# A change to a kernel

A Trainium2 kernel in raw Bass. Each change is traced through the code before it is run; then its result is given, and at the end why.

## The inputs

From the reference program:

~~~python
kernel_name = 'mk_conv_preact_d2_conv_nchw512_6231d8'
~~~

The reference program's inputs, by name, type and shape:

~~~text
x: float32 [16, 512, 32, 32]
L0_conv_q_w: float32 [512, 512]
L0_conv_kv_w: float32 [1024, 512]
L0_conv_dw_w: float32 [512, 1, 3, 3]
L0_conv_dw_b: float32 [512]
L0_conv_bn_gamma: float32 [512]
L0_conv_bn_beta: float32 [512]
L0_conv_bn_mean: float32 [512]
L0_conv_bn_var: float32 [512]
L0_conv_pw_w: float32 [512, 512, 1, 1]
L0_conv_pw_b: float32 [512]
L0_conv_proj_w: float32 [512, 512]
L0_conv_proj_b: float32 [512]
L0_conv_enh1_w: float32 [512, 512]
L0_conv_enh1_b: float32 [512]
L0_conv_enh2_w: float32 [512, 512]
L0_conv_enh2_b: float32 [512]
L1_conv_bias: float32 [512]
L1_conv_up_filter: float32 [12]
L1_conv_down_filter: float32 [12]
~~~

## The kernel

This version passes the check below. Parts that the changes do not touch are left out, as marked.

~~~python
from contextlib import ExitStack
import concourse.bass as bass
from concourse import mybir
F32 = mybir.dt.float32
F32R = mybir.dt.float32r
I32 = mybir.dt.int32
U32 = mybir.dt.uint32
ALU = mybir.AluOpType
ACT = mybir.ActivationFunctionType
AX = mybir.AxisListType
P = 128
B, C, H, W = 16, 512, 32, 32
N = H * W
CT = C // P
NT = N // P
HALF = 512
HEADS, POOL = 8, 7
AG = POOL * POOL
PAIR = 2 * AG
AGS = HEADS * AG
HD = C // HEADS
SCALE = float(HD) ** -0.5
GROUP = C // 32
GN_EPS, BN_EPS = 1e-5, 1e-5
SLOPE, CLAMP, ROOT2 = 0.2, 256.0, 2.0 ** 0.5
TAPS = 12
FILT = TAPS + 32
WIN = [(i * H // POOL, -(-(i + 1) * H // POOL)) for i in range(POOL)]
MR, MC = 4, 8
PHASES = (2 * H + TAPS - 2) // 2
WH, WW = MR + 5, MC + 5
WIN_N = WH * WW
PT_N = 4 * MR * MC
ROWS, COLS = range(0, PHASES, MR), range(0, PHASES, MC)
PADH = 5 + ROWS[-1] + MR
SPANS = [(max(0, n - 5), max(0, 5 - n), min(W, n + MC) - max(0, n - 5)) for n in COLS]
PATCHES = [(m, n) for m in ROWS for n in COLS]
ITEMS = len(PATCHES) // 2
STEPS = 2 * ITEMS
RING = 4
CHAIN_BEFORE, CHAIN_IMAGE = 36, 77
PCHAIN_BEFORE, PCHAIN_IMAGE = 24, 27
STAT1_AT, NORM1_AT, PAD1_AT = 1, 2, 8
BN_AT, ROWS_AT, STAT_AT, NORM_AT, XN_AT = 4, 12, 17, 18, 24
MIX_AT, PW_AT, TURN_AT = 27, 42, 47
NORM_PARTS = 6
PX_BANKS = (0, 4, 5, 2)
BANK_ROWS = HALF // W
SECTION_OF = [0 if m - 5 + WH <= BANK_ROWS else 1 if m - 5 < BANK_ROWS else 2 for m, n in PATCHES]
SECTION_PATCHES = [[p for p in range(len(PATCHES)) if SECTION_OF[p] == z] for z in range(3)]
SECTION_ROWS = [(max(0, PATCHES[ps[0]][0] - 5), min(H, PATCHES[ps[-1]][0] - 5 + WH)) for ps in SECTION_PATCHES]
Z_AT = {ITEMS * pair + SECTION_PATCHES[z][-1] // 2 + 2: (pair, z) for pair in range(2) for z in range(3)}
Z_LAST = (1, 2)
def z_bank(pair, z, c):
    return 2 * ((3 * pair + z) % 2) + c
def down_part(p):
    z = SECTION_OF[p]
    k0, l0, first = PATCHES[p][0] - 5, PATCHES[p][1] - 5, SECTION_ROWS[z][0]
    k_lo, k_hi, l_lo, l_hi = max(0, k0), min(H, k0 + WH), max(0, l0), min(W, l0 + WW)
    return (z, slice(k_lo - first, k_hi - first), slice(l_lo, l_hi),
            slice(k_lo - k0, k_hi - k0), slice(l_lo - l0, l_hi - l0))
def build(nc, x, wq, wk, wvT, pwT, projT, proj, w1T, w2T, dw_w, dw_b, bn_g, bn_b, bn_m, bn_v, pw_b,
          proj_b, enh1_b, enh2_b, bias, up_f, down_f, out, agent_dram, filt_dram):
    with ExitStack() as ctx:
        def sb(name, shape, dt=F32):
            return ctx.enter_context(nc.sbuf_tensor(name, shape, dt))
        def overlay(name, shape):
            with nc.sbuf_tensor(name, shape, F32) as full:
                pass
            return full, sb(name + "_r", shape, F32R)
        def sem(name):
            return ctx.enter_context(nc.semaphore(name))
# ... lines 73 to 85 left out
        xn, xn_r = overlay("xn", [P, CT, N])
# ... lines 87 to 93 left out
        MIX = AGS + 4 * CT * AG
# ... lines 95 to 100 left out
        def part(start, *shape, of=reg_a):
            n = 1
            for k in shape:
                n *= k
            names = "abcd"[:len(shape)]
            return of[:, start:start + n].rearrange(f"p ({' '.join(names)}) -> p {' '.join(names)}",
                                                       **dict(zip(names, shape)))
# ... lines 108 to 112 left out
        BAND_N = PADH * WW
        XPAD = CT * len(COLS) * BAND_N
        xpad_run = part(0, CT, len(COLS), BAND_N)
        xpad = part(0, CT, len(COLS), BAND_N).rearrange("p t n (h w) -> p t n h w", w=WW)
        LOW = 2 * len(COLS) * BAND_N
# ... lines 118 to 127 left out
        kmax_run, ksum_run = reg_y[:, 0:AGS], reg_y[:, AGS:2 * AGS]
        qp = reg_y[:, 2 * AGS:6 * AGS].rearrange("p (s a) -> p s a", s=4)
        g_q_lo = reg_y_r[:, 6 * AGS:(6 + CT) * AGS].rearrange("p (t a) -> p t a", t=CT)
        YPT = RING * HALF
        rowsum = reg_y[:, YPT:YPT + CT * POOL * W].rearrange("p (t i w) -> p t i w", t=CT, i=POOL)
        CPAD = YPT + CT * POOL * W
        cpad = reg_y[:, CPAD:CPAD + CT * (POOL + 2) ** 2].rearrange("p (t i j) -> p t i j", t=CT, i=POOL + 2)
        PWT = CPAD + CT * (POOL + 2) ** 2
# ... lines 136 to 138 left out
        ATI = PWT + CT * C
        at_in = reg_y[0:PAIR, ATI:ATI + CT * P].rearrange("p (t d) -> p t d", t=HEADS // 2)
        kmax = sb("kmax", [PAIR, HEADS // 2])
        ones = sb("ones", [P, 1])
        krec = sb("krec", [PAIR, HEADS // 2])
# ... lines 144 to 155 left out
        psum = ctx.enter_context(nc.psum_tensor("psum", [P, 8, HALF], F32))
# ... lines 157 to 171 left out
        xn_ready, pool_ready, conv_ready = sem("xn_ready"), sem("pool_ready"), sem("conv_ready")
# ... lines 173 to 178 left out
        x_high, x_low = sem("x_high"), sem("x_low")
# ... lines 180 to 182 left out
        ksub_ready, kexp_ready, ksum_run_ready, ksum_made = sem("ksub_ready"), sem("kexp_ready"), sem("ksum_run_ready"), sem("ksum_made")
        xT_made = sem("xT_made")
        xT_ready = [sem("xT_ready_act"), sem("xT_ready_dve")]
        krec_ready = sem("krec_ready")
        sq_made, qsub_ready, qexp_ready, qrec_ready, qp_ready = (
            sem("sq_made"), sem("qsub_ready"), sem("qexp_ready"), sem("qrec_ready"), sem("qp_ready"))
        px_made, px_ready, agg_made, agg_ready = sem("px_made"), sem("px_ready"), sem("agg_made"), sem("agg_ready")
        f_made, f_ready, m_made, m_ready = sem("f_made"), sem("f_ready"), sem("m_made"), sem("m_ready")
# ... lines 191 to 201 left out
        def tiles(w):
            return w.rearrange("(t p) n -> p t n", p=P)
        def cols(v):
            return v.rearrange("(t p) -> p t", p=P)
        def row(v):
            return v.rearrange("(a n) -> a n", a=1)
        def token_tile(nt):
            start = 2 * P * (nt // 2) + nt % 2
            return slice(start, start + 2 * P - 1, 2)
        def carry(eng, mine):
            k = carried[mine] % 8
            carried[mine] += 1
            eng.tensor_tensor(idle[mine][:, k:k + 1], ident[:, 0:1], ident[:, 1:2], ALU.mult)
        def ring(n, k):
            return x_ring[n % 3][:, k, :].rearrange("p (t s) -> p t s", t=CT)
        def flat(ap):
            return ap.rearrange("p t n -> p (t n)")
        @block.sync
        def _(sp):
            def load_x(i, first=False):
                for t in range(CT):
                    sp.dma_start(xin[:, t, :], x[i].rearrange("(t p) n -> t p n", p=P)[t])\
                        .then_inc(x_first[t] if first else x_loaded, 16)
            def load_pw():
                sp.dma_start(w_pwT, tiles(pwT)).then_inc(pw_load, 16)
            def mix_bounce(i):
                sp.wait_ge(mix_ready, i + 1)
                sp.dma_start(agent_dram[1].rearrange("(a c) -> a c", a=AG), mix_out).then_inc(mix_stored, 16)
                sp.wait_ge(mix_stored, 16 * i + 16)
                sp.dma_start(mix_in.rearrange("p t i j -> p t (i j)"),
                             agent_dram[1].rearrange("(t p a) -> p t a", t=CT, p=P)).then_inc(mix_loaded, 16)
            def agent_bounce(i, first=False):
                sp.wait_ge(pwo_ready, i + 1)
                sp.dma_start(agent_dram[0].rearrange("(t p a) -> p t a", t=CT, p=P), pwo).then_inc(at_stored, 16)
                sp.wait_ge(at_stored, 16 * i + 16)
                if not first:
                    sp.wait_ge(at_turned, i)
                for hh in range(2):
                    src = agent_dram[0].rearrange("(t h i d) -> h i t d", t=HEADS // 2, h=2, i=AG)[hh]
                    sp.dma_start(at_in[AG * hh:AG * hh + AG, :, HD * hh:HD * hh + HD], src).then_inc(at_loaded, 16)
            def store(b, pair, half):
                sp.wait_ge(z_ready, 12 * b + 6 * pair + (4 if half == 0 else 6))
                for c in range(2):
                    t = 2 * pair + c
                    sp.dma_start(out[b].rearrange("(t p) n -> t p n", p=P)[t, :, HALF * half:HALF * half + HALF],
                                 x2[:, t, HALF * half:HALF * half + HALF]).then_inc(x2_moved, 16)
# ... lines 248 to 263 left out
            def image(b, ahead):
                sp.wait_ge(sq_made, NT * (b + 1))
                for pair in range(2):
                    sp.dma_start(xwin[WIN_N + pair:WIN_N + pair + 1].rearrange("p k (j c) -> p (k j) c", j=2),
                                 bass.AP(tensor=bias.tensor, offset=2 * P * pair, ap=[[0, 2 * RING], [1, 2 * P]]))\
                        .then_inc(bias_load, 16)
                if ahead:
                    sp.wait_ge(x2_ready, 8 * b + 8)
                    load_x(b + 1)
                    load_pw()
                store(b, 0, 0)
                store(b, 0, 1)
                if ahead:
                    mix_bounce(b + 1)
                store(b, 1, 0)
                if ahead:
                    agent_bounce(b + 1)
                store(b, 1, 1)
# ... lines 282 to 286 left out
        def _(pool):
            links = [0]
            def link(ins, base, carried=True):
                links[0] += 1
                ins.then_inc(pchain, 1)
                pool.wait_ge(pchain, base + links[0])
                if not carried:
                    carry(pool, 0)
# ... lines 295 to 351 left out
            def image(b, ahead):
                links[0] = 0
                base = PCHAIN_BEFORE + PCHAIN_IMAGE * b
                for n in range(NT):
                    pool.wait_ge(qrec_ready, NT * b + n + 1)
                    e = qp[:, n % 4, :].rearrange("p (h a) -> p h a", h=HEADS)
                    r = qsum[:, n % 2, :].rearrange("p (h o) -> p h o", o=1).broadcast_to([P, HEADS, AG])
                    pool.tensor_tensor(e, e, r, ALU.mult).then_inc(qp_ready, 1)
                    if n == NT - 1:
                        pool.wait_ge(kexp_ready, NT * b + NT)
                        for k in range(1, NT):
                            ins = pool.tensor_tensor(ksum_run, pT[:, 0, :] if k == 1 else ksum_run, pT[:, k, :], ALU.add)
                            if k < NT - 1:
                                link(ins, base)
                        ins.then_inc(ksum_run_ready, 1)
                def border(t):
                    pool.memset(xpad_run[:, t, :, 0:5 * WW], 0.0)
                    pool.memset(xpad_run[:, t, :, (5 + H) * WW:BAND_N], 0.0)
                    pool.memset(xpad[:, t, 0, 5:5 + H, 0:SPANS[0][1]], 0.0)
                    pool.memset(xpad[:, t, len(COLS) - 1, 5:5 + H, SPANS[-1][2]:WW], 0.0).then_inc(border_ready, 1)
                pool.wait_ge(agg_made, b + 1)
                carry(pool, 0)
                border(0)
                border(1)
                for i in range(8):
                    nh, f = i // 4, i % 4
                    cs = slice(HALF * nh, HALF * nh + HALF)
                    pool.wait_ge(h1_full, 8 * b + i + 1)
                    pool.tensor_tensor(h1_lo[:, f, cs], h1_tmp[:, i % 2, :], h1_hi[:, f, cs].bitcast(F32), ALU.subtract)\
                        .then_inc(h1_low, 1)
                pool.wait_ge(x2_ready, NT * b + NT)
                carry(pool, 0)
                border(2)
                border(3)
                if ahead:
                    agent_conv(b + 1, base)
                if ahead:
                    assert links[0] == PCHAIN_IMAGE, ("PCHAIN_IMAGE", links[0])
            with pool.Fori(0, B - 1, 1) as b:
                image(b, True)
            image(B - 1, False)
        @block.scalar
        def _(act):
            def copy(out_, in_, scale=1.0):
                return act.activation(out_, in_, ACT.Copy, scale=scale)
            def norm_x(i, t):
                act.wait_ge(norm_ready, i + 1)
                act.activation(xn[:, t, :], xin[:, t, :], ACT.Identity, scale=rstd[0][:, t:t + 1],
                               bias=shift[0][:, t:t + 1]).then_inc(xn_ready, 1)
            def turn_agents(i):
                act.wait_ge(at_turned, i + 1)
                copy(at_bd, psum[:, 1, 0:AGS].rearrange("p (t a) -> p t a", a=PAIR), SCALE).then_inc(at_ready, 1)
            def g_copy(i, g):
                act.wait_ge(g_made, 8 * i + g + 1)
                copy((g_k_hi if g < CT else g_q_hi)[:, g % CT, :], psum[:, 4 + g % 4, 0:AGS]).then_inc(g_high, 1)
            act.dma_start(tapw[:], dw_w.rearrange("(t p) k -> p t k", p=P)).then_inc(par_load, 16)
            for j, v in enumerate((dw_b, bn_g, bn_b, bn_m, bn_v, pw_b, enh1_b, proj_b)):
                act.dma_start(par[:, j, :], cols(v)).then_inc(par_load, 16)
            for dst, src, loaded in ((pw_in, proj, p1_load), (p1_in, w1T, p1_load), (w_pwT, pwT, pw_load), (w_k[:], wk, kq_load),
                                     (w_q[:], wq, kq_load), (w_vT[:], wvT, v_load), (w_projT[:], projT, proj_load),
                                     (w2_in, w2T, w2_load)):
                act.dma_start(dst, tiles(src)).then_inc(loaded, 16)
            for t in range(CT):
                norm_x(0, t)
            turn_agents(0)
            for g in range(8):
                g_copy(0, g)
            def image(b, ahead):
                def xT_copy(n):
                    act.wait_ge(xT_made, NT * b + n + 1)
                    copy(xT[:, n, :], psum[:, 4, :]).then_inc(xT_ready[0], 1)
                def sT_copy(n):
                    act.wait_ge(sk_made, NT * b + n + 1)
                    copy(pT[:, n, :], psum[:, n % 2, 0:AGS]).then_inc(sT_ready, 1)
                def x_split(n):
                    if n == 0:
                        act.wait_ge(xn_ready, CT * (b + 1))
                    if n >= 3:
                        act.wait_ge(sq_made, NT * b + n - 2)
                    copy(ring(n, 0), xn[:, :, token_tile(n)]).then_inc(x_high, 1)
                def k_exp(n):
                    act.wait_ge(ksub_ready, NT * b + n + 1)
                    act.activation(pT[:, n, :], pT[:, n, :], ACT.Exp).then_inc(kexp_ready, 1)
                def q_exp(n):
                    act.wait_ge(qsub_ready, NT * b + n + 1)
                    act.activation(qp[:, n % 4, :], qp[:, n % 4, :], ACT.Exp).then_inc(qexp_ready, 1)
                def px_copy(t):
                    act.wait_ge(px_made, 4 * b + t + 1)
                    copy(pxT[:, t, :], psum[:, PX_BANKS[t], 0:AGS]).then_inc(px_ready, 1)
                def qT_copy(n):
                    act.wait_ge(qT_made, NT * b + n + 1)
                    copy(qT_hi[0:PAIR, n], psum[0:PAIR, 6, :].rearrange("p (t n) -> p t n", t=4))\
                        .then_inc(qT_ready[0], 1)
                x_split(0)
                for n in range(NT):
                    if n + 1 < NT:
                        x_split(n + 1)
                    sT_copy(n)
                    if n % 2 == 0:
                        xT_copy(n)
                    if n:
                        q_exp(n - 1)
                    if n >= 3 and n % 2:
                        qT_copy(n - 3)
                q_exp(7)
                k_exp(0)
# ... lines 458 to 461 left out
                for t in range(4):
                    px_copy(t)
                act.wait_ge(krec_ready, b + 1)
                for t in range(4):
                    act.wait_ge(f_made, 4 * b + t + 1)
                    copy(f_hi[:, t, :], psum[0:PAIR, 4 + t, :], krec[:, t:t + 1]).then_inc(f_ready, 1)
                for t in range(1, 4):
                    act.wait_ge(m_made, 4 * b + t + 1)
                    copy(m_hi[:, t, :], psum[0:PAIR, t, :], krec[:, t:t + 1]).then_inc(m_high, 1)
                for i in range(8):
                    nh, f = i // 4, i % 4
# ... lines 473 to 475 left out
                def pad(t, n):
                    c0, at, cn = SPANS[n]
                    act.activation(xpad[:, t, n, 5:5 + H, at:at + cn],
                                   x2[:, t, :].rearrange("p (h w) -> p h w", h=H)[:, :, c0:c0 + cn],
                                   ACT.Identity, scale=rstd[1][:, t:t + 1], bias=shift[1][:, t:t + 1])\
                        .then_inc(xpad_ready[0], 1)
# ... lines 482 to 484 left out
                def win_copy(s):
                    act.wait_ge(win_made, STEPS * b + s + 1)
                    copy(xwin[0:WIN_N, s % RING, :], psum[0:WIN_N, 4 + s % 2, :]).then_inc(win_ready, 1)
                def relu(s):
                    act.wait_ge(up_made, STEPS * b + s + 1)
                    act.activation(ypt[:, s % RING, :], psum[:, 6 + s % 2, :], ACT.Relu, scale=1.0 - SLOPE)\
                        .then_inc(relu_ready, 1)
# ... lines 492 to 500 left out
                        if s == PAD1_AT:
                            act.wait_ge(norm1_ready, 2 * b + 2)
                        pad(2, s - PAD1_AT)
                    if ahead:
                        if XN_AT <= s < XN_AT + CT:
                            norm_x(b + 1, s - XN_AT)
                        if s == TURN_AT:
                            turn_agents(b + 1)
                if ahead:
                    for g in range(8):
                        g_copy(b + 1, g)
            act.wait_ge(v_b1, 1)
            with act.Fori(0, B - 1, 1) as b:
                image(b, True)
            image(B - 1, False)
        @block.vector
        def _(dve):
            links = [0]
            def link(ins, base, carried=True):
                links[0] += 1
                ins.then_inc(chain, 1)
                dve.wait_ge(chain, base + links[0])
                if not carried:
                    carry(dve, 1)
            def rsqrt(v, y, base, part=None):
                a, c = nt1[:, 0:v.shape[1]], nt2[:, 0:v.shape[1]]
                if part in (None, 0):
                    link(dve.tensor_scalar(a.bitcast(U32), v.bitcast(U32), 1, None, ALU.logical_shift_right), base)
                    link(dve.tensor_scalar(y.bitcast(I32), a.bitcast(I32), -1.0, float(0x5F3759DF), ALU.mult, ALU.add), base)
                    link(dve.tensor_scalar(v, v, -0.5, None, ALU.mult), base)
                for step in range(1, 4):
                    if part in (None, step):
                        link(dve.tensor_tensor(a, y, v, ALU.mult), base)
                        link(dve.tensor_tensor(c, a, y, ALU.mult), base)
                        link(dve.scalar_tensor_tensor(y, c, 1.5, y, ALU.add, ALU.mult), base)
            def bn_stats(src, t, half):
                return dve.bn_stats(bns[:, t, half, :], src[:, t, HALF * half:HALF * half + HALF])
            def channel_stats(tiles_, base, ready):
                for t in tiles_:
                    ins = dve.bn_aggr(stat[:, t, :], bns[:, t])
                ts = slice(tiles_[0], tiles_[-1] + 1)
                link(ins, base)
                link(dve.tensor_tensor(nt1[:, 0:len(tiles_)], stat[:, ts, 0], stat[:, ts, 0], ALU.mult), base)
                dve.tensor_tensor(stat[:, ts, 1], stat[:, ts, 1], nt1[:, 0:len(tiles_)], ALU.add).then_inc(ready, 1)
            def group_norm(made, i, bank, which, tiles_, base, ready, part=None):
                n = len(tiles_)
                ts = slice(tiles_[0], tiles_[-1] + 1)
                if part in (None, 0):
# ... lines 549 to 552 left out
                    link(dve.tensor_tensor(nt1[:, 0:n], gs[:, ts, 0], gs[:, ts, 0], ALU.mult), base)
                    link(dve.scalar_tensor_tensor(nv[:, 0:n], gs[:, ts, 1], GN_EPS, nt1[:, 0:n], ALU.add, ALU.subtract), base)
                if part is None:
                    rsqrt(nv[:, 0:n], rstd[which][:, ts], base)
# ... lines 557 to 561 left out
            def pool_rows(i_img, i):
                r0, r1 = WIN[i]
                src = xin[:].rearrange("p t (h w) -> p t w h", h=H)[:, :, :, r0:r1]
                return dve.tensor_reduce(rowsum[:, :, i, :], src, AX.X, ALU.add)
            def pool_cols(j):
                c0, c1 = WIN[j]
                return dve.tensor_reduce(pooled.rearrange("p t i j -> p (t i) j")[:, :, j:j + 1],
                                         rowsum.rearrange("p t i w -> p (t i) w")[:, :, c0:c1], AX.X, ALU.add)
            def mix_copy(i, bank):
                dve.wait_ge(mix_made, i + 1)
                dve.tensor_copy(mix_out, psum[0:AG, bank, :]).then_inc(mix_ready, 1)
            def pwo_copy(i, bank, first=False):
                dve.wait_ge(pw_ready, i + 1)
                if not first:
                    dve.wait_ge(at_loaded, 32 * i)
                dve.tensor_tensor(pwo, psum[:, bank, 0:CT * AG].rearrange("p (t a) -> p t a", t=CT),
                                  par[:, 5, :].rearrange("p (t o) -> p t o", o=1).broadcast_to([P, CT, AG]), ALU.add)\
                    .then_inc(pwo_ready, 1)
            def g_rest(i, g):
                dve.wait_ge(g_high, 8 * i + g + 1)
                hi, lo = (g_k_hi, g_k_lo) if g < CT else (g_q_hi, g_q_lo)
                dve.tensor_tensor(lo[:, g % CT, :], psum[:, 4 + g % 4, 0:AGS], hi[:, g % CT, :].bitcast(F32), ALU.subtract)\
                    .then_inc(g_low, 1)
            dve.wait_ge(pool_setup, 1)
            for t in range(CT):
                dve.wait_ge(x_first[t], 16)
                for half in range(2):
                    ins = bn_stats(xin, t, half)
# ... lines 590 to 601 left out
            link(dve.tensor_tensor(ny, ny, par[:, 1, :], ALU.mult), 0)
            link(dve.tensor_tensor(nt1, par[:, 0, :], par[:, 3, :], ALU.subtract), 0)
            link(dve.tensor_tensor(nt1, nt1, ny, ALU.mult), 0)
            link(dve.tensor_tensor(tapb[:], nt1, par[:, 2, :], ALU.add), 0)
# ... lines 606 to 620 left out
            dve.wait_ge(row_load, 16)
            dve.wait_ge(x2_moved, 16)
            dve.tensor_tensor(m_bias[0:AG, :], m_bias[0:AG, :], x2[0:AG, 0, 0:C], ALU.add).then_inc(v_bias, 1)
            pwo_copy(0, 5, first=True)
            dve.wait_ge(pe_dn, 1)
            dve.tensor_copy(op_dn[:].rearrange("p a b -> p (a b)"), psum[:, 6, 0:WIN_N]).then_inc(v_dn, 1)
            dve.wait_ge(w2_load, 16)
            link(dve.tensor_copy(flat(w_2T_hl[:, 0]), flat(w2_in)), 0)
            dve.tensor_tensor(flat(w_2T_hl[:, 1]), flat(w2_in), flat(w_2T_hl[:, 0]).bitcast(F32), ALU.subtract).then_inc(w_split, 1)
            for g in range(8):
                g_rest(0, g)
            assert links[0] == CHAIN_BEFORE, ("CHAIN_BEFORE", links[0])
            def image(b, ahead):
                links[0] = 0
                base = CHAIN_BEFORE + CHAIN_IMAGE * b
                def k_max(n):
                    dve.wait_ge(sT_ready, NT * b + n + 1)
                    ins = dve.tensor_tensor(kmax_run, pT[:, 0, :] if n == 1 else kmax_run, pT[:, n, :], ALU.max)
                    if n < NT - 1:
                        link(ins, base)
                    else:
                        ins.then_inc(kmax_run_ready, 1)
                def k_max_end():
                    dve.wait_ge(kmax_turned, b + 1)
                    dve.tensor_reduce(kmax[:], psum[0:PAIR, 0, :].rearrange("p (t n) -> p t n", t=4), AX.X, ALU.max)\
                        .then_inc(kmax_ready, 1)
                def k_sub(n):
                    if n == 0:
                        dve.wait_ge(kmax_spread, b + 1)
                    dve.tensor_tensor(pT[:, n, :], pT[:, n, :], psum[:, 1, 0:AGS], ALU.subtract).then_inc(ksub_ready, 1)
                def xT_copy(n):
                    dve.wait_ge(xT_made, NT * b + n + 1)
                    dve.tensor_copy(xT[:, n, :], psum[:, 5, :]).then_inc(xT_ready[1], 1)
                def q_sub(n):
                    dve.wait_ge(sq_made, NT * b + n + 1)
                    s = psum[:, 2 + n % 2, 0:AGS].rearrange("p (h a) -> p h a", h=HEADS)
                    link(dve.tensor_reduce(qmax[:, n % 2, :].rearrange("p (h o) -> p h o", o=1), s, AX.X, ALU.max), base)
                    dve.tensor_tensor(qp[:, n % 4, :].rearrange("p (h a) -> p h a", h=HEADS), s,
                                      qmax[:, n % 2, :].rearrange("p (h o) -> p h o", o=1).broadcast_to([P, HEADS, AG]),
                                      ALU.subtract).then_inc(qsub_ready, 1)
                def q_sum(n):
                    dve.wait_ge(qexp_ready, NT * b + n + 1)
                    if n >= 2:
                        dve.wait_ge(qp_ready, NT * b + n - 1)
                    link(dve.tensor_reduce(qsum[:, n % 2, :].rearrange("p (h o) -> p h o", o=1),
                                           qp[:, n % 4, :].rearrange("p (h a) -> p h a", h=HEADS), AX.X, ALU.add), base)
                    dve.reciprocal(qsum[:, n % 2, :], qsum[:, n % 2, :]).then_inc(qrec_ready, 1)
                def qT_rest(n):
                    hi, src = qT_hi[0:PAIR, n], psum[0:PAIR, 6 + n % 2, :].rearrange("p (t n) -> p t n", t=4)
                    if n % 2:
                        dve.wait_ge(qT_made, NT * b + n + 1)
                        dve.tensor_copy(hi, src).then_inc(qT_ready[1], 1)
                    dve.wait_ge(qT_ready[n % 2], 4 * b + n // 2 + 1)
                    dve.tensor_tensor(qT_lo[0:PAIR, n], src, hi.bitcast(F32), ALU.subtract).then_inc(qT_low, 1)
                def x_rest(n):
                    dve.wait_ge(x_high, NT * b + n + 1)
                    dve.tensor_tensor(ring(n, 1), xn[:, :, token_tile(n)], ring(n, 0).bitcast(F32), ALU.subtract)\
                        .then_inc(x_low, 1)
                x_rest(0)
                for n in range(NT):
                    if n + 1 < NT:
                        x_rest(n + 1)
                    if n:
                        k_max(n)
                    if n % 2:
                        xT_copy(n)
                    if n == NT - 1:
                        q_sub(6)
                        k_max_end()
                        q_sum(5)
                    elif n:
                        q_sub(n - 1)
                        if n > 1:
                            q_sum(n - 2)
                    if n == 3:
                        dve.wait_ge(x2_moved, 16 + 16 * 8 * b)
                    if n >= 3:
                        qT_rest(n - 3)
                q_sub(7)
                k_sub(0)
                k_sub(1)
                q_sum(6)
                q_sum(7)
                qT_rest(5)
                k_sub(2)
                k_sub(3)
                qT_rest(6)
                for n in range(4, NT):
                    k_sub(n)
                qT_rest(7)
                dve.wait_ge(ksum_made, b + 1)
                dve.reciprocal(krec[:], psum[0:PAIR, 1, 0:CT]).then_inc(krec_ready, 1)
                dve.wait_ge(agg_made, b + 1)
                for hh in range(2):
                    r, c = slice(HD * hh, HD * hh + HD), slice(AG * hh, AG * hh + AG)
                    ins = dve.tensor_copy(agg[r, :, c], psum[r, 0, 0:AGS].rearrange("p (t a) -> p t a", a=PAIR)[:, :, c])
                ins.then_inc(agg_ready, 1)
                dve.wait_ge(krec_ready, b + 1)
                def rest(low, high, src, t, ready, n):
                    dve.wait_ge(ready, n)
                    return dve.scalar_tensor_tensor(low[:, t, :], src, krec[:, t:t + 1], high[:, t, :].bitcast(F32),
                                                    ALU.mult, ALU.subtract)
                for t in range(4):
                    rest(f_lo, f_hi, psum[0:PAIR, 4 + t, :], t, f_ready, 4 * b + t + 1).then_inc(f_low, 1)
                dve.wait_ge(m_made, 4 * b + 1)
                link(dve.scalar_tensor_tensor(m_tmp, psum[0:PAIR, 0, :], krec[:, 0:1], m_bias[:], ALU.mult, ALU.add), base)
                link(dve.tensor_copy(m_hi[:, 0, :], m_tmp), base)
                link(dve.tensor_tensor(m_lo[:, 0, :], m_tmp, m_hi[:, 0, :].bitcast(F32), ALU.subtract), base, carried=False)
                def h1_again(i):
                    dve.wait_ge(h1_ready, 8 * b + i + 1)
                    if i >= 2:
                        dve.wait_ge(h1_low, 8 * b + i - 1)
                    dve.tensor_scalar(h1_tmp[:, i % 2, :], psum[:, (4 + i) % 8, :], b1p[:, i % 4:i % 4 + 1], 0.0,
                                      ALU.add, ALU.max).then_inc(h1_full, 1)
# ... lines 735 to 738 left out
                def pad(t, n):
                    c0, at, cn = SPANS[n]
                    dve.tensor_scalar(xpad[:, t, n, 5:5 + H, at:at + cn],
                                      x2[:, t, :].rearrange("p (h w) -> p h w", h=H)[:, :, c0:c0 + cn],
                                      rstd[1][:, t:t + 1], shift[1][:, t:t + 1], ALU.mult, ALU.add)\
                        .then_inc(xpad_ready[1], 1)
# ... lines 745 to 762 left out
                def leaky(s):
                    dve.wait_ge(relu_ready, STEPS * b + s + 1)
                    y = ypt[:, s % RING, :]
                    dve.scalar_tensor_tensor(y, psum[:, 6 + s % 2, :], SLOPE, y, ALU.mult, ALU.add).then_inc(up_read, 1)
                def clamp(s):
                    dve.wait_ge(up_read, STEPS * b + s + 1)
                    y = ypt[:, s % RING, :]
                    dve.tensor_scalar(y, y, CLAMP / ROOT2, -CLAMP / ROOT2, ALU.min, ALU.max).then_inc(y_ready, 1)
                def z_add(pair, z):
                    dve.wait_ge(z_made, 6 * b + 3 * pair + z + 1)
                    if z:
                        dve.wait_ge(z_ready, 12 * b + 6 * pair + 2 * z)
                    r0, r1 = SECTION_ROWS[z]
                    for c in range(2):
                        xs = x2[:, 2 * pair + c, W * r0:W * r1]
                        dve.tensor_tensor(xs, psum[:, z_bank(pair, z, c), 0:W * (r1 - r0)], xs, ALU.add).then_inc(z_ready, 1)
# ... lines 779 to 804 left out
                            ins.then_inc(pool_ready, 1)
                    if 0 <= s - NORM_AT < NORM_PARTS:
                        group_norm(gstat_ready, b + 1, 2, 0, range(CT), base, norm_ready, s - NORM_AT)
                    if s == MIX_AT + 1:
                        mix_copy(b + 1, 0)
                    if s == PW_AT + 1:
                        pwo_copy(b + 1, 0)
                z_add(*Z_LAST)
                if ahead:
                    for g in range(8):
                        g_rest(b + 1, g)
                    assert links[0] == CHAIN_IMAGE, ("CHAIN_IMAGE", links[0])
            with dve.Fori(0, B - 1, 1) as b:
                image(b, True)
            image(B - 1, False)
        @block.tensor
        def _(pe):
            def mm(out_, lhsT, rhs, start, stop, **kw):
                return pe.matmul(out_, lhsT, rhs, start=start, stop=stop, **kw)
            def mm3(out_, a_hi, a_lo, b_hi, b_lo, first, last):
                mm(out_, a_hi, b_lo, first, False)
                mm(out_, a_lo, b_hi, False, False)
                return mm(out_, a_hi, b_hi, False, last)
            def group_stats(i, bank, tiles_, ready, made):
                pe.wait_ge(ready, i + 1)
                ts = slice(tiles_[0], tiles_[-1] + 1)
                mm(psum[:, bank, 0:2 * len(tiles_)], gmean[:], stat[:, ts, :].rearrange("p t s -> p (t s)"), True, True)\
                    .then_inc(made, 1)
            def mix(i, bank):
                pe.wait_ge(pn_ready, i + 1)
                for t in range(CT):
                    ins = mm(psum[0:AG, bank, P * t:P * t + P], pooled[:, t].rearrange("p i j -> p (i j)"), ident[:],
                             True, True)
                ins.then_inc(mix_made, 1)
            def pointwise(i, bank):
                pe.wait_ge(pw_load, 16 * (i + 1))
                pe.wait_ge(conv_ready, i + 1)
                for o in range(CT):
                    for k in range(CT):
                        ins = mm(psum[:, bank, AG * o:AG * o + AG], w_pwT[:, k, P * o:P * o + P],
                                 conv[:, k].rearrange("p i j -> p (i j)"), k == 0, k == CT - 1)
                ins.then_inc(pw_ready, 1)
            def turn_agents(i):
                pe.wait_ge(at_loaded, 32 * (i + 1))
                for t in range(HEADS // 2):
                    ins = pe.transpose(psum[:, 1, PAIR * t:PAIR * t + PAIR], at_in[:, t, :], ident[0:PAIR, 0:PAIR])
                ins.then_inc(at_turned, 1)
            def fold_agents(i, prior):
                pe.wait_ge(at_ready, i + 1)
                for g in range(8):
                    prior(g)
                    w = w_k if g < CT else w_q
                    for t in range(HEADS // 2):
                        ins = mm(psum[:, 4 + g % 4, PAIR * t:PAIR * t + PAIR], w[:, t, P * (g % CT):P * (g % CT) + P],
                                 at_bd[:, t, :], True, True)
                    ins.then_inc(g_made, 1)
# ... lines 861 to 881 left out
            def first_prior(g):
                if g == 1:
                    pe.wait_ge(pwo_ready, 1)
                if g == 2:
                    pe.wait_ge(v_dn, 1)
                if g == 3:
                    pe.wait_ge(mix_ready, 1)
                if g >= 4:
                    pe.wait_ge(g_low, g - 3)
# ... lines 891 to 895 left out
            def image(b, ahead):
                def k_scores(n):
                    if n >= 2:
                        pe.wait_ge(sT_ready, NT * b + n - 1)
                    pe.wait_ge(x_low, NT * b + n + 1)
                    for k in range(CT):
                        ins = mm3(psum[:, n % 2, 0:AGS], ring(n, 0)[:, k, :], ring(n, 1)[:, k, :],
                                  g_k_hi[:, k, :], g_k_lo[:, k, :], k == 0, k == CT - 1)
                    ins.then_inc(sk_made, 1)
                def turn_max():
                    pe.wait_ge(kmax_run_ready, b + 1)
                    for t in range(4):
                        ins = pe.transpose(psum[0:PAIR, 0, P * t:P * t + P], kmax_run[:, PAIR * t:PAIR * t + PAIR], ident[:])
                    ins.then_inc(kmax_turned, 1)
                def spread_max():
                    pe.wait_ge(kmax_ready, b + 1)
                    for t in range(4):
                        ins = mm(psum[:, 1, PAIR * t:PAIR * t + PAIR], kmax[:, t:t + 1].broadcast_to([PAIR, P]),
                                 ident[0:PAIR, 0:PAIR], True, True)
                    ins.then_inc(kmax_spread, 1)
                def turn_x(n):
                    if n >= 2:
                        pe.wait_ge(xT_ready[n % 2], 4 * b + n // 2)
                    for k in range(CT):
                        ins = pe.transpose(psum[:, 4 + n % 2, P * k:P * k + P], xn[:, k, token_tile(n)], ident[:])
                    ins.then_inc(xT_made, 1)
                def q_scores(n):
                    if n >= 2:
                        pe.wait_ge(qsub_ready, NT * b + n - 1)
                    for k in range(CT):
                        ins = mm3(psum[:, 2 + n % 2, 0:AGS], ring(n, 0)[:, k, :], ring(n, 1)[:, k, :],
                                  g_q_hi[:, k, :], g_q_lo[:, k, :], k == 0, k == CT - 1)
                    ins.then_inc(sq_made, 1)
                def aggregate_x(n):
                    pe.wait_ge(kexp_ready, NT * b + n + 1)
                    if n == 0:
                        for j in range(2):
                            pe.wait_ge(xT_ready[j], 4 * b + 4)
                        pe.wait_ge(qsub_ready, NT * b + NT - 1)
                    for t in range(CT):
                        ins = mm(psum[:, PX_BANKS[t], 0:AGS], xT[:, n, P * t:P * t + P], pT[:, n, :], n == 0, n == NT - 1)
                        if n == NT - 1:
                            ins.then_inc(px_made, 1)
                def turn_q(n):
                    pe.wait_ge(qp_ready, NT * b + n + 1)
                    if n >= 2:
                        pe.wait_ge(qT_low, NT * b + n - 1)
                    for t in range(4):
                        ins = pe.transpose(psum[0:PAIR, 6 + n % 2, P * t:P * t + P],
                                           qp[:, n % 4, PAIR * t:PAIR * t + PAIR], ident[:])
                    ins.then_inc(qT_made, 1)
                pe.wait_ge(g_low, 8 * (b + 1))
                pe.wait_ge(xn_ready, CT * (b + 1))
                for n in range(NT):
                    k_scores(n)
                    turn_x(n)
                    if n:
                        q_scores(n - 1)
                    if n >= 3:
                        turn_q(n - 3)
                turn_max()
                q_scores(7)
                turn_q(5)
                spread_max()
                turn_q(6)
                for n in range(NT):
                    aggregate_x(n)
                    if n == 1:
                        turn_q(7)
                pe.wait_ge(px_ready, 4 * b + 4)
                pe.wait_ge(ksum_run_ready, b + 1)
                for t in range(4):
                    ins = mm(psum[0:PAIR, 1, t:t + 1], ksum_run[:, PAIR * t:PAIR * t + PAIR], ones[:], True, True)
                ins.then_inc(ksum_made, 1)
                for t in range(4):
                    for k in range(CT):
                        ins = mm(psum[:, 0, PAIR * t:PAIR * t + PAIR], w_vT[:, k, P * t:P * t + P],
                                 pxT[:, k, PAIR * t:PAIR * t + PAIR], k == 0, k == CT - 1)
                ins.then_inc(agg_made, 1)
                pe.wait_ge(agg_ready, b + 1)
                for t in range(4):
                    if t == 0:
                        pe.wait_ge(px_ready, 4 * b + 4)
                    if t >= 2:
                        pe.wait_ge(qT_low, NT * b + NT - 2 + t - 1)
                    mm(psum[0:PAIR, 4 + t, :], agg[:, t, :], w_p1[:, t, :], True, True).then_inc(f_made, 1)
                for t in range(4):
                    if t == 3:
                        pe.wait_ge(qsub_ready, NT * b + NT)
                    mm(psum[0:PAIR, t, :], agg[:, t, :], w_projT[:, t, :], True, True).then_inc(m_made, 1)
                for i in range(8):
                    nh, f = i // 4, i % 4
                    if i == 0:
                        pe.wait_ge(qT_low, NT * b + NT)
                    if i < 4:
                        if i == 0:
                            pe.wait_ge(f_low, 4 * b + 4)
# ... lines 993 to 1014 left out
                def cut(s):
                    if s >= 2:
                        pe.wait_ge(win_ready, STEPS * b + s - 1)
                    pair, item = s // ITEMS, s % ITEMS
                    for j in range(2):
                        m, n = PATCHES[2 * item + j]
                        for c in range(2):
                            at = P * (2 * j + c)
                            ins = pe.transpose(psum[0:WIN_N, 4 + s % 2, at:at + P],
                                               xpad_run[:, 2 * pair + c, n // MC, WW * m:WW * (m + WH)], ident[:])
                    ins.then_inc(win_made, 1)
                def up(s):
                    pe.wait_ge(win_ready, STEPS * b + s + 1)
                    if s >= 2:
                        pe.wait_ge(up_read, STEPS * b + s - 1)
                    rows, pair = slice(0, WIN_N + 2), s // ITEMS
                    mm(psum[:, 6 + s % 2, :], op_up[:, pair, :], xwin[rows, s % RING, :], True, True).then_inc(up_made, 1)
                def down(s):
                    pe.wait_ge(y_ready, STEPS * b + s + 1)
# ... lines 1034 to 1088 left out
                    def prior(g):
                        if g < 2:
                            pe.wait_ge(win_ready, STEPS * (b + 1))
                        elif g < 4:
                            pe.wait_ge(up_read, STEPS * (b + 1))
                        else:
                            pe.wait_ge(g_low, 8 * (b + 1) + g - 3)
# ... lines 1096 to 1099 left out
def kernel(**inputs):
# ... lines 1101 to 1103 left out
    def a(name):
        return np.asarray(inputs[name])
# ... lines 1106 to 1121 left out
    args = [nc.dram_tensor(k, v.shape, mybir.dt.from_np(v.dtype), kind="ExternalInput").ap() for k, v in arrays.items()]
    out = nc.dram_tensor("out", (B, C, N), F32, kind="ExternalOutput").ap()
    agent_dram = nc.dram_tensor("agent_scratch", (2, C * AG), F32, kind="Internal").ap()
    filt_dram = nc.dram_tensor("filter_scratch", (2, FILT), F32, kind="Internal").ap()
# ... lines 1126 to 1129 left out
~~~

## The check

Each version is built for the chip and then run in the instruction-level simulator with its race detector on. The run must end, and the outputs must be finite and agree with the reference within bounds. A version can fail by a data race, a semaphore race, a deadlock, NaN or inf, wrong values, a read of memory that it has not written, or a refusal by the build. The simulator fills memory that was never written with NaN and refuses most reads of bytes that still belong to an earlier tile.

## Change 1, to the kernel above

~~~diff
--- before.py
+++ after.py
@@ -404,6 +404,12 @@
             def g_copy(i, g):
                 act.wait_ge(g_made, 8 * i + g + 1)
                 copy((g_k_hi if g < CT else g_q_hi)[:, g % CT, :], psum[:, 4 + g % 4, 0:AGS]).then_inc(g_high, 1)
+            def x_split(i, n):
+                if n == 0:
+                    act.wait_ge(xn_ready, CT * (i + 1))
+                if n >= 3:
+                    act.wait_ge(sq_made, NT * i + n - 2)
+                copy(ring(n, 0), xn[:, :, token_tile(n)]).then_inc(x_high, 1)
             act.dma_start(tapw[:], dw_w.rearrange("(t p) k -> p t k", p=P)).then_inc(par_load, 16)
             for j, v in enumerate((dw_b, bn_g, bn_b, bn_m, bn_v, pw_b, enh1_b, proj_b)):
                 act.dma_start(par[:, j, :], cols(v)).then_inc(par_load, 16)
@@ -414,6 +420,8 @@
             for t in range(CT):
                 norm_x(0, t)
             turn_agents(0)
+            x_split(0, 0)
+            x_split(0, 1)
             for g in range(8):
                 g_copy(0, g)
             def image(b, ahead):
@@ -423,12 +431,6 @@
                 def sT_copy(n):
                     act.wait_ge(sk_made, NT * b + n + 1)
                     copy(pT[:, n, :], psum[:, n % 2, 0:AGS]).then_inc(sT_ready, 1)
-                def x_split(n):
-                    if n == 0:
-                        act.wait_ge(xn_ready, CT * (b + 1))
-                    if n >= 3:
-                        act.wait_ge(sq_made, NT * b + n - 2)
-                    copy(ring(n, 0), xn[:, :, token_tile(n)]).then_inc(x_high, 1)
                 def k_exp(n):
                     act.wait_ge(ksub_ready, NT * b + n + 1)
                     act.activation(pT[:, n, :], pT[:, n, :], ACT.Exp).then_inc(kexp_ready, 1)
@@ -442,10 +444,9 @@
                     act.wait_ge(qT_made, NT * b + n + 1)
                     copy(qT_hi[0:PAIR, n], psum[0:PAIR, 6, :].rearrange("p (t n) -> p t n", t=4))\
                         .then_inc(qT_ready[0], 1)
-                x_split(0)
                 for n in range(NT):
-                    if n + 1 < NT:
-                        x_split(n + 1)
+                    if 2 <= n + 1 < NT:
+                        x_split(b, n + 1)
                     sT_copy(n)
                     if n % 2 == 0:
                         xT_copy(n)
@@ -507,6 +508,8 @@
                         if s == TURN_AT:
                             turn_agents(b + 1)
                 if ahead:
+                    x_split(b + 1, 0)
+                    x_split(b + 1, 1)
                     for g in range(8):
                         g_copy(b + 1, g)
             act.wait_ge(v_b1, 1)
@@ -577,6 +580,10 @@
                 dve.tensor_tensor(pwo, psum[:, bank, 0:CT * AG].rearrange("p (t a) -> p t a", t=CT),
                                   par[:, 5, :].rearrange("p (t o) -> p t o", o=1).broadcast_to([P, CT, AG]), ALU.add)\
                     .then_inc(pwo_ready, 1)
+            def x_rest(i, n):
+                dve.wait_ge(x_high, NT * i + n + 1)
+                dve.tensor_tensor(ring(n, 1), xn[:, :, token_tile(n)], ring(n, 0).bitcast(F32), ALU.subtract)\
+                    .then_inc(x_low, 1)
             def g_rest(i, g):
                 dve.wait_ge(g_high, 8 * i + g + 1)
                 hi, lo = (g_k_hi, g_k_lo) if g < CT else (g_q_hi, g_q_lo)
@@ -627,6 +634,8 @@
             dve.wait_ge(w2_load, 16)
             link(dve.tensor_copy(flat(w_2T_hl[:, 0]), flat(w2_in)), 0)
             dve.tensor_tensor(flat(w_2T_hl[:, 1]), flat(w2_in), flat(w_2T_hl[:, 0]).bitcast(F32), ALU.subtract).then_inc(w_split, 1)
+            x_rest(0, 0)
+            x_rest(0, 1)
             for g in range(8):
                 g_rest(0, g)
             assert links[0] == CHAIN_BEFORE, ("CHAIN_BEFORE", links[0])
@@ -672,22 +681,17 @@
                         dve.tensor_copy(hi, src).then_inc(qT_ready[1], 1)
                     dve.wait_ge(qT_ready[n % 2], 4 * b + n // 2 + 1)
                     dve.tensor_tensor(qT_lo[0:PAIR, n], src, hi.bitcast(F32), ALU.subtract).then_inc(qT_low, 1)
-                def x_rest(n):
-                    dve.wait_ge(x_high, NT * b + n + 1)
-                    dve.tensor_tensor(ring(n, 1), xn[:, :, token_tile(n)], ring(n, 0).bitcast(F32), ALU.subtract)\
-                        .then_inc(x_low, 1)
-                x_rest(0)
                 for n in range(NT):
-                    if n + 1 < NT:
-                        x_rest(n + 1)
+                    if 2 <= n + 1 < NT:
+                        x_rest(b, n + 1)
                     if n:
                         k_max(n)
                     if n % 2:
                         xT_copy(n)
                     if n == NT - 1:
+                        q_sum(5)
                         q_sub(6)
                         k_max_end()
-                        q_sum(5)
                     elif n:
                         q_sub(n - 1)
                         if n > 1:
@@ -696,10 +700,10 @@
                         dve.wait_ge(x2_moved, 16 + 16 * 8 * b)
                     if n >= 3:
                         qT_rest(n - 3)
+                q_sum(6)
                 q_sub(7)
                 k_sub(0)
                 k_sub(1)
-                q_sum(6)
                 q_sum(7)
                 qT_rest(5)
                 k_sub(2)
@@ -708,13 +712,13 @@
                 for n in range(4, NT):
                     k_sub(n)
                 qT_rest(7)
-                dve.wait_ge(ksum_made, b + 1)
-                dve.reciprocal(krec[:], psum[0:PAIR, 1, 0:CT]).then_inc(krec_ready, 1)
                 dve.wait_ge(agg_made, b + 1)
                 for hh in range(2):
                     r, c = slice(HD * hh, HD * hh + HD), slice(AG * hh, AG * hh + AG)
                     ins = dve.tensor_copy(agg[r, :, c], psum[r, 0, 0:AGS].rearrange("p (t a) -> p t a", a=PAIR)[:, :, c])
                 ins.then_inc(agg_ready, 1)
+                dve.wait_ge(ksum_made, b + 1)
+                dve.reciprocal(krec[:], psum[0:PAIR, 1, 0:CT]).then_inc(krec_ready, 1)
                 dve.wait_ge(krec_ready, b + 1)
                 def rest(low, high, src, t, ready, n):
                     dve.wait_ge(ready, n)
@@ -811,6 +815,8 @@
                         pwo_copy(b + 1, 0)
                 z_add(*Z_LAST)
                 if ahead:
+                    x_rest(b + 1, 0)
+                    x_rest(b + 1, 1)
                     for g in range(8):
                         g_rest(b + 1, g)
                     assert links[0] == CHAIN_IMAGE, ("CHAIN_IMAGE", links[0])
@@ -955,23 +961,22 @@
                         turn_q(n - 3)
                 turn_max()
                 q_scores(7)
+                spread_max()
                 turn_q(5)
-                spread_max()
                 turn_q(6)
                 for n in range(NT):
                     aggregate_x(n)
-                    if n == 1:
-                        turn_q(7)
+                turn_q(7)
                 pe.wait_ge(px_ready, 4 * b + 4)
-                pe.wait_ge(ksum_run_ready, b + 1)
-                for t in range(4):
-                    ins = mm(psum[0:PAIR, 1, t:t + 1], ksum_run[:, PAIR * t:PAIR * t + PAIR], ones[:], True, True)
-                ins.then_inc(ksum_made, 1)
                 for t in range(4):
                     for k in range(CT):
                         ins = mm(psum[:, 0, PAIR * t:PAIR * t + PAIR], w_vT[:, k, P * t:P * t + P],
                                  pxT[:, k, PAIR * t:PAIR * t + PAIR], k == 0, k == CT - 1)
                 ins.then_inc(agg_made, 1)
+                pe.wait_ge(ksum_run_ready, b + 1)
+                for t in range(4):
+                    ins = mm(psum[0:PAIR, 1, t:t + 1], ksum_run[:, PAIR * t:PAIR * t + PAIR], ones[:], True, True)
+                ins.then_inc(ksum_made, 1)
                 pe.wait_ge(agg_ready, b + 1)
                 for t in range(4):
                     if t == 0:
@@ -980,6 +985,8 @@
                         pe.wait_ge(qT_low, NT * b + NT - 2 + t - 1)
                     mm(psum[0:PAIR, 4 + t, :], agg[:, t, :], w_p1[:, t, :], True, True).then_inc(f_made, 1)
                 for t in range(4):
+                    if t == 1:
+                        pe.wait_ge(krec_ready, b + 1)
                     if t == 3:
                         pe.wait_ge(qsub_ready, NT * b + NT)
                     mm(psum[0:PAIR, t, :], agg[:, t, :], w_projT[:, t, :], True, True).then_inc(m_made, 1)
~~~

### Trace

1. Hunks in order.
 - ACT: `x_split(i, n)` is hoisted; `x_split(0, 0)` and `x_split(0, 1)` follow `turn_agents(0)`; inside the image only n = 2..7 remain; `x_split(b + 1, 0)` and `x_split(b + 1, 1)` precede the closing `g_copy`s. Touches `x_ring` slots 0 and 1, `xn`, `xn_ready`, `x_high`.
 - DVE: `x_rest(i, n)` moves in the same way (`x_low`); `q_sum(5)` goes before `q_sub(6)`; `q_sum(6)` goes before `q_sub(7)`; the `krec` reciprocal goes after the `agg` copy.
 - PE: `spread_max` before `turn_q(5)`; `turn_q(7)` after all `aggregate_x`; the ksum matmuls (bank 1) after the w_vT matmuls (bank 0); a new `krec_ready` wait at t == 1 of the m matmuls.

2. Counts of `x_high` and `x_low`. The prelude adds 2, image 0 adds n = 2..7 (6), giving 8 = NT, and image 0's end adds 2 more for image 1. `k_scores(0)` of image b waits `x_low` at 8b+1; in image 1 that is 9, produced by `x_rest(1, 0)`. In the loop, trip n = 0 does nothing and n = 1 splits slot 2. `image(14, True)` makes the pair for image 15, and `image(15, False)` makes none. Each semaphore has one incrementing engine. The counts agree.

3. Is `xn` finished when the early split reads it? `act.wait_ge(xn_ready, CT * (i + 1))` stands at n == 0; for i = 1 it asks 8, and `norm_x(1, 0..3)` ran at s = 24..27 on ACT itself. n = 1 follows that wait on the same engine. DVE reads `xn` after `x_high`, so the order carries over. Closed.

4. Are slots 0 and 1 free at the end of image b? Their last readers there are `q_scores(6)` and `q_scores(7)`. Both signal `sq_made`, their results pass `qsub_ready`, and ACT's `q_exp(7)` waits `qsub_ready` at 8b+8, long before the new split. The DVE half is gated by `x_high`, behind the same ACT order. Slots are not overwritten early.

5. Does `x_ring` share bytes with something still live? Its allocation is left out. Earlier, `x_split(0)` followed `g_copy(7)` and so the tail of PE and DVE work; now it runs after ACT's own last steps. STEPS is 50, and in the printed helpers `win_copy(49)` needs `cut(49)`, and `relu(49)` needs `up(49)`, so `xpad` and `xwin` would be consumed by then. `ypt` is still used by `clamp` and `down`. In the prelude DVE may still read `w2_in`, whose view is also left out. No printed line puts `x_ring` over either, so no fault can be derived, but the question stays partly open.

6. Can the earlier `q_sum(5)` stall? It waits `qexp_ready` 8b+6: `q_exp(5)` runs in ACT trip 6 after `q_sub(5)`, which DVE issued in trip 6. It also waits `qp_ready` 8b+4, from Pool n = 3, needing `q_sum(3)`. Neither needs `q_sub(6)`. `q_sum(6)` waits `qexp_ready` 8b+7, from ACT trip 7 after `q_sub(6)`, already issued, and `sT_copy(7)`, which needs only `k_scores(7)`. It also needs `qp_ready` 8b+5. Links remain one each, so CHAIN_IMAGE is still 77.

7. PE order: `turn_max`, `q_scores(7)`, `spread_max`, `turn_q(5)`. `spread_max` waits `kmax_ready`; `k_max_end` on DVE follows `q_sum(5)` and `q_sub(6)`, needing `kmax_turned` and `sq_made` 8b+7, both made before. DVE needs nothing from `turn_q(5)` before that point. Bank 1 was last read by `sT_copy(7)`, which stands behind `kmax_run_ready` through `k_max(7)`. `turn_q(5)` needs `qp_ready` 8b+6, from `q_sum(5)`, and `qT_low` 8b+4, from `qT_rest(3)` in trip 6. `turn_q(6)` needs `qp_ready` 8b+7 and `qT_low` 8b+5: `q_sum(6)` and `qT_rest(4)`. All advance.

8. Does `turn_q(7)` after eight `aggregate_x` form a cycle? `aggregate_x(7)` needs `kexp_ready` 8b+8, hence `k_sub(7)`. DVE issues `k_sub(4..7)` before `qT_rest(7)`, the only DVE step that needs `turn_q(7)`; ACT's `qT_copy` serves even n only. `qT_rest(5)` and `qT_rest(6)` need `turn_q(5)` and `turn_q(6)`, both ahead of aggregation. ACT's k_exp lines 458-461 are left out. Pool's `qp_ready` 8b+8 comes before its `kexp_ready` wait. `turn_q(7)` overwrites bank 7 after `qT_low` 8b+6, that is after `qT_rest(5)`. No cycle on printed lines.

9. Banks after aggregation. The w_vT matmuls write bank 0 after `px_ready` 4b+4, so `px_copy(0)` has read it. ksum writes bank 1 after `ksum_run_ready`; Pool started that sum after `kexp_ready` 8b+8, which implies every `k_sub` read of bank 1. DVE reads bank 0 while PE writes bank 1; the Trainium skill says collisions are per bank and quadrant, so these differ.

10. Does anything order bank 1 against the later m matmul? Before, `agg_ready` came after the reciprocal; now it comes before it. At t = 1 PE writes bank 1, and the added `pe.wait_ge(krec_ready, b + 1)` stands first; the reciprocal raises `krec_ready` on completion. t = 0 writes bank 0, read by the copy before `agg_ready`. PE issues ksum before waiting `agg_ready`, and DVE reaches the reciprocal without needing m, so no mutual wait arises. The diff supplies exactly the lost order.

11. `agg_made` used to imply ksum had read `ksum_run`; it no longer does. Who relied on it? Pool's `border(0)` and `border(1)` write `xpad_run` through `part(0, ...)`, whose default is `reg_a`; `ksum_run` is in `reg_y`. DVE writes `agg`, only its diagonal blocks, so its other entries must persist and it is not scratch over `ksum_run`. ACT's `f_hi`, and DVE's `f_lo` and `m_tmp`, come after `krec_ready`, hence after ksum. `turn_q(7)`'s read of `qp` still precedes `agg_made`. Closed.

12. `krec` consumers: ACT waits `krec_ready` before `f_hi`; DVE waits it on itself before `rest`, which matters since the Trainium skill warns that DVE's drain does not make a same-engine read after write safe. f at t = 2 and 3 still waits `qT_low` 8b+7 and 8b+8 for banks 6 and 7, and `qT_rest(7)` precedes the `agg` copy.

13. Prelude liveness: DVE's `x_rest(0, 0)` waits ACT, which waits `at_turned`, from PE after SP's bounce, from `pwo_copy(0, 5)`, earlier on DVE. PE lines 861-881 are left out. g_copy still follows and needs PE and `g_rest`. No cycle is visible.

14. Weighing: every moved wait and bank has a closing line. The riskiest accesses are bank 1's overwrite, closed by the `krec_ready` wait, and the early writes to `x_ring`, closed for its own readers by `q_exp(7)`'s wait but resting on unseen placement for aliases. The forecast is a pass, with a data race as the leftover risk.

Verdict before the run: it passes the check (chance of passing: 77 in 100).

### Result

The version passed the check.

## Why change 1 passed

A near version failed with a data race:

~~~text
PsumBankConflict: PSUM bank conflict (core 0): PE WRITE(psum) and the earlier DVE READ(psum) both use PSUM bank 1, partitions 0-31, and nothing orders them: the earlier instruction is DVE instruction #159 and engine PE is only synchronized with DVE instructions through #158.
Prior Instruction I-1863 : DVE Reciprocal wait:S[ksum_made]>=R[DVE_tmp_1810] out=[dt.float32@krec_set:[[4, 98], [1, 4]]] in=[dt.float32@psum_set+512:[[4096, 98], [1, 4]]]  update:S[krec_ready]++1
[cut]
~~~

From that version to this one:

~~~diff
--- before.py
+++ after.py
@@ -986,4 +986,6 @@
                     mm(psum[0:PAIR, 4 + t, :], agg[:, t, :], w_p1[:, t, :], True, True).then_inc(f_made, 1)
                 for t in range(4):
+                    if t == 1:
+                        pe.wait_ge(krec_ready, b + 1)
                     if t == 3:
                         pe.wait_ge(qsub_ready, NT * b + NT)
~~~

The change puts DVE's reciprocal, `dve.reciprocal(krec[:], psum[0:PAIR, 1, 0:CT])`, behind the `agg` copy. In the old order that reciprocal came before the copy that raises `agg_ready`. PE's `pe.wait_ge(agg_ready, b + 1)` therefore also ordered its later write of bank 1 after the reciprocal's read. In the new order `agg_ready` is raised first and says nothing about the reciprocal.

PE writes bank 1 again at t == 1 of `mm(psum[0:PAIR, t, :], agg[:, t, :], w_projT[:, t, :], True, True)`. The added `pe.wait_ge(krec_ready, b + 1)` stands just before it, and the reciprocal raises `krec_ready` on completion.

The near version lacks only those two lines. Its message names the DVE Reciprocal waiting on `ksum_made` as the earlier read, in bank 1, partitions 0-31, with PE synchronized only through DVE #158 while the read is #159. That the PE write is the t == 1 matmul is likely: the message text shown does not print that instruction, but the two added lines sit there and the conflict is gone.

The deciding rule, that two engines on one bank and quadrant must be ordered, is in the message and in the Trainium skill's PSUM page, which says such a collision raises an error and mostly corrupts the read. The near version was not run on a chip.

The trace in hindsight. Step 10 decided it: it found the order that `agg_ready` used to give and the `krec_ready` wait that replaces it. The near version's run confirms that this wait is needed. Recounted: `x_low` reaches 9 for image 1's first `k_scores`, and the `qp_ready` and `qT_low` values of steps 6 to 8 agree with the code. Steps 5, 8 and 13 rested on left-out lines (the `x_ring` and `w2_in` placement, the k_exp lines, the PE prelude); step 5 also used the STEPS value of 50, which follows from the printed constants. The pass settles, for the checker, the open doubt of step 5 about `x_ring` sharing bytes. It settles nothing about the chip.

To carry over. When a PSUM read is moved behind the semaphore increment that used to cover it, find the next write by another engine to that bank and check that it is still ordered after the moved read, for instance by a wait on a semaphore raised by the moved read itself or by a later compute instruction of the reading engine.
